# A change to a kernel

A Trainium2 kernel in raw Bass. Each change is traced through the code before it is run; then its result is given, and at the end why.

## The inputs

From the reference program:

~~~python
kernel_name = 'mk_gnn_resnorm_d4_gnn_r32_8bfa0f'
~~~

The reference program's inputs, by name, type and shape:

~~~text
x: float32 [3125, 64]
src: int32 [103125]
dst: int32 [103125]
edge_attr_32: float32 [103125, 32]
edge_weight: float32 [103125]
edge_weight1: float32 [103125, 1]
L0_gnn_W1: float32 [129, 64]
L0_gnn_b1: float32 [64]
L0_gnn_W2: float32 [64, 64]
L0_gnn_b2: float32 [64]
L1_gnn_We: float32 [32, 64]
L1_gnn_be: float32 [64]
L1_gnn_W1: float32 [64, 64]
L1_gnn_b1: float32 [64]
L1_gnn_W2: float32 [64, 64]
L1_gnn_b2: float32 [64]
L1_gnn_eps_gin: float32 []
L1_gnn_gamma: float32 [64]
L1_gnn_beta: float32 [64]
L2_gnn_layer_weights: float32 [4]
~~~

## The kernel

This version passes the check below. Parts that the changes do not touch are left out, as marked.

~~~python
from contextlib import ExitStack
import numpy as np
import concourse.bass as bass
from concourse import mybir
N, F, E, ED = 3125, 64, 103125, 32
P = 128
NB = -(-N // P)
NP = NB * P
SBE = 8 * P
NSB = -(-E // SBE)
EP = NSB * SBE
# ... lines 12 to 26 stand in the diff
SPAN = 47
FG = 80
# ... lines 29 to 33 left out
HALF = 96
# ... lines 35 to 37 left out
KTOT = K2 + K3
CORDER = [0, NCH] + list(range(1, NCH))
# ... lines 40 to 48 stand in the diff
NC_HT, NC_DEG, NC_LEAKY, NC_X2 = 11, 19, 24, 41
NCT_X1, NCT_H1, NCT_H2, NCT_DEG = 7, 14, 19, 24
NCA_H1, NCA_H2, NCA_ROOT = 7, 12, 13
DEGB = (4, 5, 6, 7, 0)
# ... lines 53 to 56 left out
def build(nc, x, src, dst, eattr, ew, ew1, W1_0, b1_0, W2_0, b2_0, We, be, W1_1, b1_1, W2_1, b2_1,
          eps_gin, gamma, beta, lw, xt, out):
    f32, i32, bf16 = mybir.dt.float32, mybir.dt.int32, mybir.dt.bfloat16
    ALU, ACT, AX = mybir.AluOpType, mybir.ActivationFunctionType, mybir.AxisListType.X
    ds = bass.ds
    ctx = ExitStack()
    with ctx:
        def sem(name):
            return ctx.enter_context(nc.semaphore(name))
# ... lines 66 to 68 left out
        def take(words):
            at = top[0]
            top[0] += words
            assert top[0] <= WORDS, (top[0], WORDS)
            return at
        def at(start, *shape, parts=P, part0=0):
            n = int(np.prod(shape))
            ap = arena[part0:part0 + parts, start:start + n]
            if len(shape) == 2:
                ap = ap.rearrange("p (a b) -> p a b", b=shape[1])
            if len(shape) == 3:
                ap = ap.rearrange("p (a b c) -> p a b c", b=shape[1], c=shape[2])
            return ap
        o_wres = take(RES * NCOL)
        o_w6 = take(STR * LASTW)
        o_iota = take(P)
        o_ident = take(P)
# ... lines 86 to 92 stand in the diff
        W6 = at(o_w6, STR, LASTW)
        iota = at(o_iota, P)
        ident = at(o_ident, P)
# ... lines 96 to 105 stand in the diff
        onesM = ones.to_broadcast([P, P])
# ... lines 107 to 114 stand in the diff
        o_oht = take(2 * 4 * P)
# ... lines 116 to 130 stand in the diff
        hiS = at(o_tab + TABW + SLICES * P // 2 + 2 * P, NSB)
        qtab0 = at(o_tab + TABW + SLICES * P // 2 + 2 * P + NSB, SLICES)
        assert TABW + SLICES * P // 2 + 2 * P + NSB + SLICES <= NT * 4 and NB * P == SLICES * PER
        G = at(o_g, 2, 8, FG)
        OH = at(o_oh, 2, 8, SPAN + 1)
        OHT = at(o_oht, 2, 4 * P, parts=2 * (SPAN + 1))
        QD = at(o_qd, 2, P, parts=2 * (SPAN + 1))
        EAT = at(o_oht, 2, 256)
        WEBD = at(o_qd, 256)
# ... lines 140 to 146 stand in the diff
        t = [o_wres]
        def tmp(words):
            a = t[0]
            t[0] += words
            assert t[0] <= o_iota
            return a
        dstN = at(tmp(SBE), SBE, parts=NROW).bitcast(i32)
        srcN = at(tmp(SBE), SBE, parts=NROW).bitcast(i32)
        ewN = at(tmp(SBE), SBE, parts=NROW)
# ... lines 156 to 176 stand in the diff
        iotaW = at(o_stage, NP)
        genB = [at(o_alo, NCOL), at(o_g, NCOL)]
# ... lines 179 to 183 left out
        gen_wn = [at(o_wrec + 8 + b, 1) for b in range(2)]
        gen_n = at(o_wrec + 10, 1)
        dcol = at(o_wrec, 8)
# ... lines 187 to 195 stand in the diff
        w1n = at(o_l1, F, parts=F)
        w2n = at(o_l1 + F, HALF, parts=F + 1)
        b1n = at(o_l1 + F + HALF, 1, parts=F)
# ... lines 199 to 211 left out
        accL = at(take(P), P)
# ... lines 213 to 216 left out
        banks = [ctx.enter_context(nc.psum_tensor(f"bank{i}", [P, CH], f32)) for i in range(8)]
        psW = [banks[0][:, 0:NB * PAIR], banks[1][:, 0:NB * PAIR]]
        psPre = [banks[2], banks[3]]
# ... lines 220 to 228 stand in the diff
        d_p = dram("d_p", [NP, F])
        d_q = dram("d_q", [NP, F])
        d_t1 = dram("d_t1", [NP, F])
        d_rec = dram("d_rec", [EPL, 4])
# ... lines 233 to 237 left out
        s.consts = sem("consts")
        s.ld_dst = sem("ld_dst")
        s.ld_src = sem("ld_src")
        s.ld_ew = sem("ld_ew")
        s.ld_ew1 = sem("ld_ew1")
        s.ld_xt = sem("ld_xt")
        s.ld_wts1 = sem("ld_wts1")
        s.ld_wtsq = sem("ld_wtsq")
# ... lines 246 to 252 stand in the diff
        s.ld_x = sem("ld_x")
        s.ld_wts = sem("ld_wts")
        s.st_p = sem("st_p")
        s.st_q = sem("st_q")
        s.prep_v = sem("prep_v")
# ... lines 258 to 263 stand in the diff
        s.wrec = two("wrec")
        s.pair_step = sem("pair_step")
        s.pair_v = two("pair_v")
# ... lines 267 to 292 left out
        s.bad = sem("bad")
# ... lines 294 to 331 left out
            return r
        R = [layer_signals(0), layer_signals(1)]
# ... lines 334 to 351 stand in the diff
                superblock(r, i, i // 2, i % 2, k, None if k is None else k // 2, None, i - NLOOP, None, i + 1 < NSB)
            if layer == 1 and quarter_end:
                quarter_end(NQ, None, None)
# ... lines 355 to 373 left out
        def start_rings(eng, names):
            for x in names:
                for each in x:
                    eng.sem_inc(each, 1)
        @block.sync
        def _(sp):
            sp.dma_start(dstN, dst.rearrange("(p e) -> p e", e=SBE)).then_inc(s.ld_dst, 16)
# ... lines 381 to 395 stand in the diff
                sp.wait_ge(r.add[b], h + 1)
                sp.dma_start(idx[:, b, :], rows(src, i)).then_inc(r.idx[b], 16)
                sp.dma_start(codes[:, b, :], d_code[ds(i, 1), :].to_broadcast([P, P])).then_inc(r.code[b], 16)
                if r is R[0]:
                    base = sp.value_load(base_row[0:1, ds(i, 1)], min_val=0, max_val=N - 1)
                    sp.wait_ge(s.st_q, 32)
                    sp.wait_ge(r.pre[b], h + 1)
                    for half in range(2):
                        sp.dma_start(QD[(SPAN + 1) * half:(SPAN + 1) * half + SPAN, b, F * half:F * half + F],
                                     d_q[ds(base, SPAN), :]).then_inc(r.qd[b], 16)
                else:
# ... lines 407 to 422 stand in the diff
            def general(r):
                with sp.Fori(0, NSB) as i:
# ... lines 425 to 427 left out
                    if r is R[1]:
# ... lines 429 to 434 stand in the diff
                sp.dma_start(genrec, d_rec[0:EP, :].rearrange("(p t) f -> p t f", t=NT)).then_inc(s.gen_rec, 16)
# ... lines 436 to 488 left out
        def _(pool):
            g = nc.gpsimd
            g.memset(ident, 0.0).then_inc(s.ident, 1)
            pool.wait_ge(s.ident, 1)
            g.affine_select(out=ident, in_=ident, compare_op=ALU.not_equal, fill=1.0, base=0,
                            pattern=[[-1, P]], channel_multiplier=1).then_inc(s.ident, 1)
# ... lines 495 to 503 stand in the diff
                pool.wait_ge(r.idx[b], 16 * (h + 1))
                pool.wait_ge(r.seg[b], h + 1)
                pool.nop(nofuse=True)
                for j in range(7):
                    g.indirect_dma_start(G[:, b, j, 0:F], None, table,
                                         bass.IndirectOffsetOnAxis(ap=idx[:, b, j:j + 1], axis=0)).then_inc(r.g[b], 16)
# ... lines 510 to 531 left out
        def _(v):
            d = nc.vector
            start_rings(v, [s.pair_v, [s.pair_step]] + [x for r in R for x in (r.agg, r.add, [r.m_agg])])
            V_IN = [0]
            def prep(ins):
# ... lines 537 to 597 stand in the diff
                return X[:, :, z, :, :].rearrange("p a r f -> p r a f")
            def rests(layer, whole, rest):
                v.wait_ge(s.tab, 5 * layer + 1)
                d.tensor_tensor(halves(rest), halves(whole), part(0), ALU.subtract).then_inc(s.tab, 1)
# ... lines 602 to 610 stand in the diff
                                rel[:, ds(8 * i, 8)].unsqueeze(2).to_broadcast([P, 8, SPAN]),
                                iotaP[:, 0:SPAN].unsqueeze(1).to_broadcast([P, 8, SPAN]), ALU.is_equal).then_inc(r.oh[b], 1)
                beside = OH[:, b][:, :, SPAN:SPAN + 1] if r is R[0] else G[:, b, :, F:F + 1]
                d.tensor_copy(beside, ewflat[:, ds(8 * i, 8)].unsqueeze(2)).then_inc(r.oh[b], 1)
            def source_one_hot(r, h, b):
                v.wait_ge(r.code[b], 16 * (h + 1))
                d.tensor_tensor(SOH, codes[:, b, :].unsqueeze(1).to_broadcast([P, SLICES, P]),
                                qtab.unsqueeze(2).to_broadcast([P, SLICES, P]), ALU.is_equal).then_inc(r.soh, 1)
            def select(r, i, h, b):
                v.wait_ge(r.y, i + 1)
                d.scalar_tensor_tensor(psY, iota[:, 0:SLICES].unsqueeze(2).to_broadcast([P, SLICES, F]), hiS[:, ds(i, 1)], psY,
                                       ALU.is_equal, ALU.mult).then_inc(r.sel, 1)
# ... lines 623 to 652 stand in the diff
                    pair_low(k, kh, b)
                select(r, i, h, b)
                v.wait_ge(r.sel, 2 * i + 2)
                v.wait_ge(r.pre[b], h + 1 + 1)
                v.wait_ge(r.g[b], 16 * 7 * (h + 1))
                rows_ = G[:, b, :, 0:F]
                d.tensor_tensor(rows_, psPre[b].rearrange("p (k f) -> p k f", f=F), rows_, ALU.add).then_inc(r.add[b], 1)
                hn, bn = following(h, b)
                if more:
                    one_hots(r, i + 1, hn, bn)
                    source_one_hot(r, hn, bn)
                if k is not None:
                    pair_outer(k, kh, b)
                v.wait_ge(r.seg[b], h + 1 + 1)
                v.wait_ge(r.agg[bn], hn + 1)
                cols = aggT[0:F + 1, ds(base, SPAN)]
                d.tensor_tensor(cols, psSeg[0:F + 1, P * b:P * b + SPAN], cols, ALU.add).then_inc(r.agg[b], 1)
            def ordered0():
                prep(d.tensor_copy(wcols, wcols0))
                prep(d.tensor_copy(iotaP, iota))
                for b in range(2):
                    prep(d.memset(G[:, b, :, F:F + 1], 1.0))
                prep(d.tensor_copy(qtab, qtab0))
# ... lines 676 to 682 stand in the diff
                d.tensor_scalar(gen_n, gen_n, 1.0, None, ALU.add).then_inc(s.gen_step, 1)
                with v.Fori(0, NT // 2) as h:
                    for b in range(2):
                        v.wait_ge(s.gen_mm[b], NT // 2 * n + h + 1)
# ... lines 687 to 694 left out
            def general(r):
                steps = 5 if r is R[0] else 3
                with v.Fori(0, NSB) as i:
# ... lines 698 to 715 left out
                    def chunk(c, w_):
                        for k in range(8):
                            v.wait_ge(r.m_mm[k % 2], 4 * (NCH + 1) * i + 4 * c + (k // 2 + 1))
                            d.tensor_tensor(genOH[k % 2][:, 0:w_], iotaW[:, ds(CH * c, w_)], dcol[:, k:k + 1].to_broadcast([P, w_]),
                                            ALU.is_equal).then_inc(r.m_oh[k % 2], 1)
# ... lines 721 to 723 left out
                        d.tensor_tensor(aggT[:, ds(CH * c, w_)], psSeg[:, 0:w_], aggT[:, ds(CH * c, w_)], ALU.add).then_inc(r.m_agg, 1)
# ... lines 725 to 730 stand in the diff
                d.memset(gen_n, -1.0).then_inc(s.gen_step, 1)
                blocks(v, gen_block)
                for b in range(2):
                    v.wait_ge(s.gen_mm[b], NB * (NT // 2) + 1)
# ... lines 735 to 914 left out
            assert cnt[0] == ND_OUT, cnt[0]
        @block.scalar
# ... lines 917 to 927 stand in the diff
                    act.dma_start(QD[row:row + 1, b, F * half:F * half + F], W1_0[2 * F:2 * F + 1, :]).then_inc(s.ld_wtsq, 16)
# ... lines 929 to 932 left out
            for g4 in range(7):
# ... lines 934 to 961 stand in the diff
                act.wait_ge(r.tr[b], h + 1 + 1)
                act.wait_ge(r.pre[b], h + 1)
                a.activation(OHT[:, b, :], psT[0:2 * (SPAN + 1), :], ACT.Copy).then_inc(r.trc[b], 1)
            def superblock(r, i, h, b, k, kh, q, mb, qh, more):
                act.wait_ge(r.add[b], h + 1 + 1)
                rows_ = G[:, b, :, 0:F]
                a.activation(rows_, rows_, ACT.Relu).then_inc(r.relu[b], 1)
                hn, bn = following(h, b)
                if more and r is R[0]:
                    product_copy(r, hn, bn)
                if k is not None:
                    act.wait_ge(s.pair_t[b], kh + 1 + 1)
                    prod = psW[b].rearrange("p (c j) -> p c j", j=PAIR)
                    if q is not None:
                        act.wait_ge(s.stg[q], 16 * qh + 16)
                        a.activation(Wres[:, :, ds(PAIR * k, PAIR)], prod[:, 0:RES, :], ACT.Copy).then_inc(s.pair_e[b], 1)
                        a.activation(stage[:, q, :, ds(PAIR * mb, PAIR)], prod[:, RES:NB, :], ACT.Copy).then_inc(s.pair_e[b], 1)
                    else:
                        a.activation(Wres[:, :, PAIR * k:PAIR * k + PAIR], prod[:, 0:RES, :], ACT.Copy).then_inc(s.pair_e[b], 1)
                        a.activation(W6[:, :, PAIR * mb:PAIR * mb + PAIR], prod[:, RES:NB, :], ACT.Copy).then_inc(s.pair_e[b], 1)
# ... lines 982 to 1066 left out
            norm(s.nd_v, ND_LN3 + 3, comb, gb, nsc, s.nd_a)
        @block.tensor
# ... lines 1069 to 1076 stand in the diff
                    pe.wait_ge(s.pq_c, g4 - 1)
                for n in range(4 * g4, min(4 * g4 + 4, NB)):
# ... lines 1079 to 1109 stand in the diff
                pe.wait_ge(r.oh[b], 2 * h + 2)
                for j in range(4):
                    last = t.transpose(psT[0:2 * (SPAN + 1), P * j:P * j + P],
                                       OH[:, b, 2 * j:2 * j + 2, :].rearrange("p k c -> p (k c)"), ident)
                last.then_inc(r.tr[b], 1)
            def products(r, h, b):
                pe.wait_ge(r.add[b], h + 1)
                if r is R[0]:
                    pe.wait_ge(r.trc[b], h + 1)
                    pe.wait_ge(r.qd[b], 32 * (h + 1))
                    for j in range(4):
                        last = t.matmul(psPre[b][:, P * j:P * j + P], OHT[:, b, P * j:P * j + P], QD[:, b, :], start=True, stop=True)
                else:
                    pe.wait_ge(r.ea[b], 16 * (h + 1))
                    for j in range(2):
                        last = t.matmul(psPre[b][:, 2 * P * j:2 * P * j + 2 * P], EAT[:, b, P * j:P * j + P], WEBD, start=True, stop=True)
# ... lines 1126 to 1132 left out
            def superblock(r, i, h, b, k, kh, q, mb, qh, more):
                hn, bn = following(h, b)
                if more and r is R[0]:
                    pe.wait_ge(r.trc[b], h + 1)
                    transposes(r, hn, bn)
                pe.wait_ge(r.relu[b], h + 1)
                pe.wait_ge(r.oh[b], 2 * h + 2)
                pe.wait_ge(r.agg[b], h + 1)
                for j in range(8):
                    last = t.matmul(psSeg[0:F + 1, P * b:P * b + SPAN], G[:, b, j, 0:F + 1], OH[:, b, j, 0:SPAN],
                                    start=j == 0, stop=j == 7)
                last.then_inc(r.seg[b], 1)
                if more:
                    products(r, hn, bn)
                    gather(r, i + 1)
                if k is not None:
# ... lines 1149 to 1166 stand in the diff
                    pe.wait_ge(s.pair_e[b], (NPAIR if layer else NLOOP) + 1)
            def gen_block(n, resident):
                pe.wait_ge(s.gen_out, (NCH + 1) * n + 1)
                def tiles(h, first, last_):
                    for b in range(2):
                        pe.wait_ge(s.gen_op[b], NT * n + 2 * h + 2)
                        for c in range(NCH + 1):
                            w_ = CH if c < NCH else LASTW
                            last = t.matmul(banks[c][:, 0:w_], genA[b], genB[b][:, CH * c:CH * c + w_],
# ... lines 1176 to 1319 left out
~~~

## The check

Each version is built for the chip and then run in the instruction-level simulator with its race detector on. The run must end, and the outputs must be finite and agree with the reference within bounds. A version can fail by a data race, a semaphore race, a deadlock, NaN or inf, wrong values, a read of memory that it has not written, or a refusal by the build. The simulator fills memory that was never written with NaN and refuses most reads of bytes that still belong to an earlier tile. The race detector takes semaphore waits and drains, with what follows from them, as order. Queue order serves between TensorE's matmuls and transposes, except in the row-tile case below; on another engine it does not order a compute instruction's write after an earlier compute instruction's read, whatever the distance. It also counts as data races, when nothing orders them, two engines on one PSUM bank and 32-partition quadrant, reads included; two matmuls from different row tiles of one tiling mode into one bank and quadrant; and two Pool instructions in which different Q7 cores both read or both write the same 16 partitions, the cores being counted from each operand's start partition. A wait on an engine's compute instruction covers its earlier compute instructions. Most reads of SBUF or PSUM bytes last written under another tensor's name are refused, padding included.

## Change 1, to the kernel above

~~~diff
--- before.py
+++ after.py
@@ -12,15 +12,21 @@
 NT = EP // P
 NROW = 16 * -(-NSB // 16)
 EPL = NROW * SBE
-WIN = 8
-PAIR = 2 * WIN
+WIN = 6
+STEP = 5
+PW = 3
+PAIR = 16
+LEAD = 4
 CH = 512
 NCH = N // CH
 LASTW = 64
 NCOL = NCH * CH + LASTW
 NPAIR = NCOL // PAIR
-NWIN = 2 * NPAIR
-TPW = 4
+NWIN = PW * NPAIR
+TPW = 2
+PT = PW * TPW
+WE = TPW * P
+WQ = NWIN // 6
 RES = 9
 STR = NB - RES
 QC = 128
@@ -40,9 +46,11 @@
 NPOS = NCH + 1
 NPIECE = NCH * NPC
 TINY = float(np.finfo(np.float32).tiny)
-C_ALL = 5
-V_BMIN, V_TMAX, V_CODE, V_WORST, V_REC, V_LO, V_ROWS = 6, 7, 13, 15, 21, 28, 29
-B_MIN, B_MAX, B_DST, B_WORST, B_EW, B_HI, B_LO = 1, 2, 3, 4, 5, 6, 7
+C_ALL = 7
+V_DST, V_MIN, V_OVER, V_BASE, V_REL, V_CODE, V_WORST = 1, 2, 3, 6, 8, 14, 15
+B_NEXT, B_MIN, B_DST, B_WORST, B_EW, B_HI = 1, 2, 3, 4, 5, 6
+L_HOLDS, L_ROW0, L_LOW, L_ROWS = 3, 4, 19, 21
+WARM = 12
 PER, SLICES, PARTS = 5 * P, 5, 3
 TABW = PARTS * NB * F // 2
 NB_Y, NB_X1, NB_WEBD = 5, 12, 15
@@ -86,7 +94,7 @@
         o_w1ab = take(P)
         o_w2 = take(HALF)
         o_be = take(F)
-        o_hi1 = take(2 * TPW * NB)
+        o_hi1 = take(PT * NB)
         o_small = take(111)
         o_lo = top[0]
         Wres = at(o_wres, RES, NCOL)
@@ -96,10 +104,10 @@
         w1ab = at(o_w1ab, P)
         w2p = at(o_w2, HALF)
         beB = at(o_be, F)
-        hi1 = at(o_hi1, 2 * TPW, NB)
+        hi1 = at(o_hi1, PT, NB)
         ones = at(o_small, 1)
-        edge8 = at(o_small + 1, 4, parts=NWIN // 4)
-        wcols0 = at(o_small + 25, PAIR)
+        first = at(o_small + 1, 6, parts=WQ)
+        wcols0 = at(o_small + 25, PW * WIN)
         first2 = at(o_small + 105, 2)
         flag = at(o_small + 107, 1, parts=1).bitcast(i32)
         worst = at(o_small + 108, 1, parts=1)
@@ -107,8 +115,8 @@
         o_xa = take(NB * F)
         o_agg = take(NP)
         o_stage = take(2 * STR * QC)
-        o_alo = take(2 * 2 * TPW * P)
-        o_outer = take(2 * 2 * TPW * NB * WIN)
+        o_alo = take(2 * PT * P)
+        o_outer = take(2 * PT * NB * WIN)
         o_tab = take(NT * 4)
         o_g = take(2 * 8 * FG)
         o_oh = take(2 * 8 * (SPAN + 1))
@@ -116,15 +124,15 @@
         o_qd = take(2 * P)
         o_rel = take(NSB * 8)
         o_ew = take(NSB * 8)
-        o_wrec = take(2 * 2 * TPW * 4)
+        o_wrec = take(2 * PT * 4)
         o_base = take(NSB)
         o_idx = take(2 * 8)
         o_lorow = take(NWIN)
         xa = at(o_xa, NB, F)
         aggT = at(o_agg, NP)
         stage = at(o_stage, 2, STR, QC)
-        alo = at(o_alo, 2, 2 * TPW, P)
-        outer = at(o_outer, 2, 2 * TPW, NB * WIN)
+        alo = at(o_alo, 2, PT, P)
+        outer = at(o_outer, 2, PT, NB * WIN)
         X = at(o_tab, TABW).bitcast(bf16).rearrange("p (a s r f) -> p a s r f", a=SLICES, s=PARTS, f=F)
         SOH = at(o_tab + TABW, SLICES * P // 2).bitcast(bf16).rearrange("p (a e) -> p a e", e=P)
         codes = at(o_tab + TABW + SLICES * P // 2, 2, P)
@@ -140,7 +148,7 @@
         rel = at(o_rel, NSB * 8)
         ewall = at(o_ew, NSB, 8)
         ewflat = at(o_ew, NSB * 8)
-        wrec = at(o_wrec, 2, 2 * TPW, 4)
+        wrec = at(o_wrec, 2, PT, 4)
         base_row = at(o_base, NSB, parts=1).bitcast(i32)
         idx = at(o_idx, 2, 8).bitcast(i32)
         lo_row = at(o_lorow, NWIN, parts=1).bitcast(i32)
@@ -156,21 +164,22 @@
         ew1N = at(tmp(SBE), SBE, parts=NSB)
         srcI = [at(tmp(SBE), SBE, parts=NROW).bitcast(i32) for _ in range(2)]
         rec = at(tmp(4 * SBE), SBE, 4, parts=NROW)
-        tmin = at(tmp(8), 8, parts=NROW)
-        tmax = at(tmp(8), 8, parts=NROW)
-        bmin = at(tmp(1), 1, parts=NROW)
-        over = at(tmp(18), 18, parts=NSB)
+        dstF = at(tmp(SBE), SBE, parts=NROW)
+        dstC = at(tmp(SBE), SBE, parts=NSB)
+        bits = at(tmp(SBE), SBE, parts=NSB)
+        over = at(tmp(6), 6, parts=NSB)
         bminD = at(tmp(NSB), NSB, parts=NSB)
-        tmaxD = at(tmp(NT), NSB, 8, parts=NSB)
-        tmaxB = at(tmp(NT), NT)
         bB = at(tmp(NSB), NSB)
-        WQ = NWIN // 4
-        below = at(tmp(NT), NT, parts=WQ)
-        lohi = at(tmp(8), 8, parts=WQ)
+        starts = at(tmp(NWIN), NWIN, parts=NSB)
+        above = at(tmp(NWIN), NWIN, parts=NSB)
+        holds = at(tmp(NWIN), NWIN, parts=NSB)
+        edges = at(tmp(2), 2, parts=NSB)
+        below = at(tmp(CH), CH, parts=WQ)
+        lohi = at(tmp(30), 30, parts=WQ)
         PQ = at(tmp(NB * P), NB, P)
         xT = at(tmp(NP), NP)
         rest0 = at(tmp(NB * F), NB, F)
-        rest1 = at(o_outer, NB, F)
+        rest1 = at(o_alo, NB, F)
         srcT = at(tmp(P), P, parts=NSB)
         hiT = at(tmp(P), P, parts=NSB)
         codeT = at(tmp(P), P, parts=NSB)
@@ -187,9 +196,10 @@
         wcol = at(o_wrec + 8, 8)
         genOH = [at(o_alo + CH * b, CH) for b in range(2)]
         w1c = at(o_oh, F)
-        lnA = at(o_outer, NB, F)
-        lnB = at(o_alo, NB, F)
-        lnS = at(o_outer + NB * F, 8, NB)
+        lnA = at(o_alo, NB, F)
+        lnB = at(o_alo + NB * F, NB, F)
+        lnS = at(o_oht, 8, NB)
+        assert 2 * NB * F <= o_tab - o_alo
         hT = at(o_stage, NP)
         h1T = at(o_tab, NP)
         o_l1 = o_g
@@ -220,9 +230,9 @@
         psT = banks[4]
         psSeg = banks[5]
         iotaP = banks[7][:, P:2 * P]
-        wcols = banks[7][:, 0:PAIR]
-        dsel = banks[7][:, PAIR:PAIR + 2 * TPW * WIN].rearrange("p (a b) -> p a b", b=WIN)
-        qtab = banks[7][:, PAIR + 2 * TPW * WIN:PAIR + 2 * TPW * WIN + SLICES]
+        wcols = banks[7][:, 0:PW * WIN]
+        dsel = banks[7][:, 32:32 + PT * WIN].rearrange("p (a b) -> p a b", b=WIN)
+        qtab = banks[7][:, 80:80 + SLICES]
         psY = banks[6][:, 0:SLICES * F].rearrange("p (r f) -> p r f", f=F)
         def dram(name, shape, dt=f32):
             return nc.dram_tensor(name, shape, dt, kind="Internal").ap()
@@ -246,7 +256,6 @@
         s.clear = sem("clear")
         s.ident = sem("ident")
         s.bc_t = sem("bc_t")
-        s.bc_c = sem("bc_c")
         s.ew_c = sem("ew_c")
         s.rec_c = sem("rec_c")
         s.hi_c = sem("hi_c")
@@ -258,6 +267,11 @@
         s.pq_t = sem("pq_t")
         s.pq_c = sem("pq_c")
         s.tab = sem("tab")
+        s.dst_c = sem("dst_c")
+        s.rec_v = sem("rec_v")
+        s.low_v = sem("low_v")
+        s.low_t = sem("low_t")
+        s.clear1 = sem("clear1")
         s.st_rec = sem("st_rec")
         s.st_code = sem("st_code")
         s.gen_rec = sem("gen_rec")
@@ -334,18 +348,23 @@
         block = ctx.enter_context(nc.Block())
         NLOOP = NCH // 2 * CH // PAIR
         NQ = NCH * CH // QC
-        def edge_loop(eng, layer, superblock, quarter_end=None):
+        def edge_loop(eng, layer, superblock, quarter_end=None, after=None):
             r = R[layer]
+            lead = 0 if layer else LEAD
+            for i in range(lead):
+                superblock(r, i, i // 2, i % 2, None, None, None, None, None, True)
+                if after:
+                    after(i)
             with eng.Fori(0, NLOOP // 16) as u:
                 for q in range(2):
                     with eng.Fori(0, 4) as m:
                         for b in range(2):
-                            h = 8 * u + 4 * q + m
-                            kh = h + layer * (NLOOP // 2)
+                            h = 8 * u + 4 * q + m + lead // 2
+                            kh = 8 * u + 4 * q + m + layer * (NLOOP // 2)
                             superblock(r, 2 * h + b, h, b, 2 * kh + b, kh, q, 2 * m + b, u + layer * (NLOOP // 16), True)
                     if quarter_end:
                         quarter_end(2 * u + q + layer * (NLOOP // 8), q, u + layer * (NLOOP // 16))
-            for i in range(NLOOP, NSB):
+            for i in range(lead + NLOOP, NSB):
                 k = i + NLOOP
                 if layer == 0 or k >= NPAIR:
                     k = None
@@ -381,15 +400,12 @@
             sp.dma_start(srcN, src.rearrange("(p e) -> p e", e=SBE)).then_inc(s.ld_src, 16)
             sp.dma_start(ewN, ew.rearrange("(p e) -> p e", e=SBE)).then_inc(s.ld_ew, 16)
             sp.dma_start(ew1N, ew1.rearrange("(p e) -> p e", e=SBE)[0:NSB, :]).then_inc(s.ld_ew1, 16)
-            for done, lo_, hi_ in ((4, 0, 16), (7, 16, NB)):
-                sp.wait_ge(s.pq_c, done)
-                sp.dma_start(d_p.rearrange("(a p) f -> p a f", p=P)[:, lo_:hi_, :], PQ[:, lo_:hi_, 0:F]).then_inc(s.st_p, 16)
-                sp.dma_start(d_q.rearrange("(a p) f -> p a f", p=P)[:, lo_:hi_, :], PQ[:, lo_:hi_, F:P]).then_inc(s.st_q, 16)
+            for to, cols, st in ((d_p, slice(0, F), s.st_p), (d_q, slice(F, P), s.st_q)):
+                for done, lo_, hi_ in ((4, 0, 16), (7, 16, NB)):
+                    sp.wait_ge(s.pq_c, done)
+                    sp.dma_start(to.rearrange("(a p) f -> p a f", p=P)[:, lo_:hi_, :], PQ[:, lo_:hi_, cols]).then_inc(st, 16)
             sp.wait_ge(s.prep_v, V_CODE)
             sp.dma_start(d_code, codeT).then_inc(s.st_code, 16)
-            sp.wait_ge(s.prep_v, V_REC)
-            sp.wait_ge(s.rec_c, 1)
-            sp.dma_start(d_rec.rearrange("(p e) f -> p e f", e=SBE), rec).then_inc(s.st_rec, 16)
             sp.wait_ge(s.flag, 1)
             sp.wait_ge(s.st_code, 16)
             def superblock(r, i, h, b, k, kh, q, mb, qh, more):
@@ -407,16 +423,23 @@
                     sp.wait_ge(r.pre[b], h + 1)
                     sp.dma_start(EAT[:, b, :], eattr[:, ds(256 * i, 256)]).then_inc(r.ea[b], 16)
                 if k is not None:
-                    sp.wait_ge(s.prep_v, V_ROWS)
+                    sp.wait_ge(s.low_v, L_ROWS)
                     sp.wait_ge(s.st_rec, 16)
-                    for w in range(2):
-                        lo = sp.value_load(lo_row[0:1, ds(2 * k + w, 1)], min_val=0, max_val=NT - TPW)
+                    for w in range(PW):
+                        lo = sp.value_load(lo_row[0:1, ds(PW * k + w, 1)], min_val=0, max_val=EP - WE)
                         if w == 0:
                             sp.wait_ge(s.pair_v[b], kh + 1)
                         sp.dma_start(wrec[:, b, w * TPW:(w + 1) * TPW, :],
-                                     d_rec.rearrange("(t p k) f -> t p k f", p=P // TPW, k=TPW)[ds(lo, TPW), :, :, :].rearrange("t p k f -> (t p) k f")).then_inc(s.wrec[b], 16)
+                                     d_rec[ds(lo, WE), :].rearrange("(p k) f -> p k f", k=TPW)).then_inc(s.wrec[b], 16)
+            def store_rec():
+                sp.wait_ge(s.rec_v, 4)
+                sp.wait_ge(s.rec_c, 2)
+                sp.dma_start(d_rec.rearrange("(p e) f -> p e f", e=SBE), rec).then_inc(s.st_rec, 16)
+            def after(i):
+                if i == 1:
+                    store_rec()
             def ordered0():
-                edge_loop(sp, 0, superblock)
+                edge_loop(sp, 0, superblock, None, after)
                 sp.wait_ge(R[0].oh[0], 2 * (NSB // 2 + 1))
                 sp.wait_ge(R[0].oh[1], 2 * (NSB // 2))
                 sp.wait_ge(R[0].pre[0], NSB // 2 + 1 + 1)
@@ -429,6 +452,7 @@
                         sp.dma_start(EAT[:, 0, :], eattr[:, ds(256 * i, 256)]).then_inc(r.m_ld, 16)
                 sp.wait_ge(r.m_agg, (NCH + 1) * NSB + 1)
             def general0():
+                store_rec()
                 sp.wait_ge(s.st_rec, 16)
                 sp.wait_ge(s.tab, 5)
                 sp.wait_ge(s.hi_c, 1)
@@ -495,9 +519,13 @@
             g.memset(ones, 1.0).then_inc(s.ident, 1)
             g.memset(at(o_qd, 2, P), 0.0).then_inc(s.clear, 1)
             g.iota(iota, pattern=[[1, P]], base=0, channel_multiplier=0, allow_small_or_imprecise_dtypes=True).then_inc(s.consts, 1)
-            g.iota(edge8, pattern=[[WIN, 4]], base=0, channel_multiplier=4 * WIN, allow_small_or_imprecise_dtypes=True).then_inc(s.consts, 1)
+            pool.wait_ge(s.ld_dst, 16)
+            g.tensor_scalar(dstC, dstN[0:NSB, :], float(N - 1), None, ALU.min).then_inc(s.dst_c, 1)
+            g.iota(first, pattern=[[PAIR, 2], [STEP, PW]], base=0, channel_multiplier=2 * PAIR, allow_small_or_imprecise_dtypes=True).then_inc(s.consts, 1)
+            g.iota(starts, pattern=[[PAIR, NPAIR], [STEP, PW]], base=0, channel_multiplier=0, allow_small_or_imprecise_dtypes=True).then_inc(s.consts, 1)
             g.iota(qtab0, pattern=[[P, SLICES]], base=0, channel_multiplier=1, allow_small_or_imprecise_dtypes=True).then_inc(s.consts, 1)
-            g.iota(wcols0, pattern=[[1, PAIR]], base=-PAIR, channel_multiplier=0, allow_small_or_imprecise_dtypes=True).then_inc(s.consts, 1)
+            g.memset(accL, 0.0).then_inc(s.consts, 1)
+            g.iota(wcols0, pattern=[[STEP, PW], [1, WIN]], base=-PAIR, channel_multiplier=0, allow_small_or_imprecise_dtypes=True).then_inc(s.consts, 1)
             g.memset(aggT, 0.0).then_inc(s.consts, 1)
             def superblock(r, i, h, b, k, kh, q, mb, qh, more):
                 table = d_p if r is R[0] else d_t1
@@ -537,61 +565,93 @@
                 V_IN[0] += 1
                 ins.then_inc(s.prep_v, 1)
                 v.wait_ge(s.prep_v, V_IN[0])
-            d.memset(w1ab[F:F + 1, :], 0.0).then_inc(s.clear, 1)
+            d.memset(w1ab[F:F + 1, :], 0.0).then_inc(s.clear1, 1)
             d.memset(w2p, 0.0).then_inc(s.clear, 1)
             d.memset(xT[F:F + 1, :], 1.0).then_inc(s.clear, 1)
             v.wait_ge(s.ld_dst, 16)
-            prep(d.tensor_copy(rec[:, :, 2], dstN))
-            dstF = rec[:, :, 2].rearrange("p (k e) -> p k e", e=P)
-            prep(d.tensor_reduce(tmin, dstF, AX, ALU.min))
-            prep(d.tensor_reduce(bmin, tmin, AX, ALU.min))
-            prep(d.tensor_reduce(tmax, dstF, AX, ALU.max))
-            prep(d.tensor_scalar(tmax, tmax, float(N - 1), None, ALU.min))
+            prep(d.tensor_copy(dstF, dstN))
+            assert V_IN[0] == V_DST
             v.wait_ge(s.ident, 3)
-            prep(d.tensor_scalar(bminD, ident[0:NSB, 0:NSB], bmin[0:NSB, :], None, ALU.mult))
-            assert V_IN[0] == V_BMIN
-            prep(d.tensor_tensor(tmaxD, tmax[0:NSB, :].unsqueeze(1).to_broadcast([NSB, NSB, 8]),
-                                 ident[0:NSB, 0:NSB].unsqueeze(2).to_broadcast([NSB, NSB, 8]), ALU.mult))
-            assert V_IN[0] == V_TMAX
+            line = dstF[0:NSB, :]
+            prep(d.tensor_scalar(bminD, ident[0:NSB, 0:NSB], line[:, 0:1], None, ALU.mult))
+            assert V_IN[0] == V_MIN
+            nxt = banks[4][0:NSB, 128:128 + WE]
+            last = SBE - WE
+            def unsorted(to, later, shift, earlier, bits_):
+                v.wait_ge(s.bad, to)
+                d.scalar_tensor_tensor(bits_, later, float(-shift), earlier, ALU.add, ALU.is_lt,
+                                       accum_out=over[:, to:to + 1]).then_inc(s.bad, 1)
+            d.scalar_tensor_tensor(bits[:, 1:SBE], line[:, 1:SBE], 0.0, line[:, 0:SBE - 1], ALU.add, ALU.is_lt,
+                                   accum_out=over[:, 0:1]).then_inc(s.bad, 1)
+            v.wait_ge(s.dst_c, 1)
+            unsorted(1, line[:, WE:SBE], WIN, dstC[:, 0:last], bits[:, 0:last])
+            v.wait_ge(s.bc_t, B_NEXT)
+            unsorted(2, nxt, WIN, dstC[:, last:SBE], bits[:, 0:WE])
+            d.scalar_tensor_tensor(over[:, 3:4], nxt[:, 0:1], 0.0, dstC[:, SBE - 1:SBE], ALU.add, ALU.is_lt).then_inc(s.bad, 1)
+            d.scalar_tensor_tensor(over[:, 4:5], line[:, 0:1], float(SPAN - 1), dstC[:, SBE - 1:SBE], ALU.add, ALU.is_lt).then_inc(s.bad, 1)
+            v.wait_ge(s.bad, 5)
+            prep(d.tensor_reduce(over[:, 5:6], over[:, 0:5], AX, ALU.max))
+            assert V_IN[0] == V_OVER
+            prep(d.tensor_copy(edges[:, 1:2], nxt[:, 0:1]))
+            v.wait_ge(s.bc_t, B_MIN)
+            prep(d.tensor_copy(base_row, banks[5][0:1, 0:NSB]))
+            prep(d.tensor_copy(bB, banks[5][:, 0:NSB]))
+            assert V_IN[0] == V_BASE
+            v.wait_ge(s.bc_t, B_DST)
+            for half in range(2):
+                prep(d.tensor_tensor(rel.rearrange("p (i k) -> p k i", k=8)[:, 4 * half:4 * half + 4, :],
+                                     banks[half][:, 0:4 * NSB].rearrange("p (k i) -> p k i", i=NSB),
+                                     bB.unsqueeze(1).to_broadcast([P, 4, NSB]), ALU.subtract))
+            assert V_IN[0] == V_REL
             v.wait_ge(s.ld_src, 16)
             prep(d.tensor_copy(srcT, srcN[0:NSB, :].rearrange("p (q k) -> p q k", k=8)[:, :, 7]))
             prep(d.tensor_scalar(hiT, srcT, float(PER), None, ALU.is_ge))
             for part in range(2, SLICES):
                 prep(d.scalar_tensor_tensor(hiT, srcT, float(PER * part), hiT, ALU.is_ge, ALU.add))
             prep(d.scalar_tensor_tensor(codeT, hiT, float(-PER), srcT, ALU.mult, ALU.add))
-            nxt = banks[4][0:NSB, 0:8]
-            hi_, lo_ = tmax[0:NSB, :], tmin[0:NSB, :]
-            v.wait_ge(s.bc_t, B_MIN)
-            d.scalar_tensor_tensor(over[:, 0:7], hi_[:, 0:7], 0.0, lo_[:, 1:8], ALU.add, ALU.subtract).then_inc(s.bad, 1)
-            d.scalar_tensor_tensor(over[:, 7:8], hi_[:, 7:8], 0.0, nxt[:, 0:1], ALU.add, ALU.subtract).then_inc(s.bad, 1)
-            d.scalar_tensor_tensor(over[:, 8:12], hi_[:, 0:4], float(WIN), lo_[:, 4:8], ALU.add, ALU.subtract).then_inc(s.bad, 1)
-            d.scalar_tensor_tensor(over[:, 12:16], hi_[:, 4:8], float(WIN), nxt[:, 0:4], ALU.add, ALU.subtract).then_inc(s.bad, 1)
-            d.scalar_tensor_tensor(over[:, 16:17], hi_[:, 7:8], float(1 - SPAN), bmin[0:NSB, :], ALU.add, ALU.subtract).then_inc(s.bad, 1)
-            v.wait_ge(s.bad, 5)
-            prep(d.tensor_reduce(over[:, 17:18], over[:, 0:17], AX, ALU.max))
-            assert V_IN[0] == V_WORST - 1 and V_CODE == V_WORST - 2
-            prep(d.tensor_copy(base_row, banks[4][0:1, 16:16 + NSB]))
-            prep(d.tensor_copy(bB, banks[4][:, 16:16 + NSB]))
+            assert V_IN[0] == V_CODE
             v.wait_ge(s.bc_t, B_WORST)
             prep(d.tensor_reduce(worst, banks[7][0:1, 0:NSB], AX, ALU.max))
+            assert V_IN[0] == V_WORST
             d.tensor_scalar(flag, worst, 0.0, None, ALU.is_gt).then_inc(s.flag, 1)
             v.wait_ge(s.flag, 1)
-            prep(d.tensor_scalar(srcI[0], srcN, P - 1, None, ALU.bitwise_and))
-            prep(d.tensor_copy(rec[:, :, 0], srcI[0]))
-            prep(d.tensor_scalar(srcI[1], srcN, 7, None, ALU.logical_shift_right))
-            prep(d.tensor_copy(rec[:, :, 1], srcI[1]))
-            assert V_IN[0] == V_REC
-            v.wait_ge(s.bc_t, B_DST)
-            for half in range(2):
-                prep(d.tensor_tensor(rel.rearrange("p (i k) -> p k i", k=8)[:, 4 * half:4 * half + 4, :],
-                                     banks[half][:, 0:4 * NSB].rearrange("p (k i) -> p k i", i=NSB),
-                                     bB.unsqueeze(1).to_broadcast([P, 4, NSB]), ALU.subtract))
-            v.wait_ge(s.consts, C_ALL)
-            v.wait_ge(s.bc_c, 2)
-            for q in range(4):
-                prep(d.tensor_scalar(below, tmaxB[0:WQ, :], edge8[:, q:q + 1], 0.0, ALU.is_lt, ALU.add, accum_out=lohi[:, q:q + 1]))
-            prep(d.tensor_scalar(lohi[:, 4:8], lohi[:, 0:4], float(NT - TPW), None, ALU.min))
-            assert V_IN[0] == V_LO
+            def records():
+                d.tensor_scalar(srcI[0], srcN, P - 1, None, ALU.bitwise_and).then_inc(s.rec_v, 1)
+                d.tensor_scalar(srcI[1], srcN, 7, None, ALU.logical_shift_right).then_inc(s.rec_v, 1)
+                v.wait_ge(s.rec_v, 2)
+                d.tensor_copy(rec[:, :, 0], srcI[0]).then_inc(s.rec_v, 1)
+                d.tensor_copy(rec[:, :, 1], srcI[1]).then_inc(s.rec_v, 1)
+            def low(ins):
+                V_LOW[0] += 1
+                ins.then_inc(s.low_v, 1)
+                v.wait_ge(s.low_v, V_LOW[0])
+            V_LOW = [0]
+            def after(i):
+                if i == 0:
+                    low(d.scalar_tensor_tensor(edges[:, 0:1], ident[0:NSB, 0:1], -4096.0, line[:, 0:1], ALU.mult, ALU.add))
+                    low(d.tensor_scalar(above, starts, edges[:, 0:1], None, ALU.is_gt))
+                    low(d.scalar_tensor_tensor(holds, starts, edges[:, 1:2], above, ALU.is_le, ALU.mult))
+                    assert V_LOW[0] == L_HOLDS
+                    records()
+                if i == 1:
+                    v.wait_ge(s.low_t, 1)
+                    low(d.tensor_copy(lohi[:, 0:6], banks[0][0:WQ, 0:6]))
+                    assert V_LOW[0] == L_ROW0
+                    for q in range(6):
+                        for half in range(2):
+                            v.wait_ge(s.low_t, 2 + 2 * q + half)
+                            low(d.tensor_scalar(below, banks[half][0:WQ, :], first[:, q:q + 1], 0.0, ALU.is_lt, ALU.add,
+                                                accum_out=lohi[:, 6 + 6 * half + q:7 + 6 * half + q]))
+                if i == 2:
+                    low(d.tensor_tensor(lohi[:, 18:24], lohi[:, 6:12], lohi[:, 12:18], ALU.add))
+                    low(d.scalar_tensor_tensor(lohi[:, 18:24], lohi[:, 0:6], float(SBE), lohi[:, 18:24], ALU.mult, ALU.add))
+                    low(d.tensor_scalar(lohi[:, 24:30], lohi[:, 18:24], float(-SBE), float(EP - WE), ALU.add, ALU.min))
+                    assert V_LOW[0] == L_LOW
+                    v.wait_ge(s.low_t, 14)
+                    for half in range(2):
+                        low(d.tensor_copy(lo_row.rearrange("p (a q) -> p q a", q=6)[:, 3 * half:3 * half + 3, :],
+                                          banks[half][0:1, 0:3 * WQ].rearrange("p (q a) -> p q a", a=WQ)))
+                    assert V_LOW[0] == L_ROWS
             def halves(x_):
                 return x_.rearrange("p (r a) f -> p r a f", a=SLICES)
             def part(z):
@@ -602,9 +662,7 @@
                 v.wait_ge(s.tab, 5 * layer + 3)
                 d.tensor_tensor(halves(rest), halves(rest), part(1), ALU.subtract).then_inc(s.tab, 1)
             rests(0, PQ[:, :, 0:F], rest0)
-            v.wait_ge(s.bc_t, B_LO)
-            prep(d.tensor_copy(lo_row.rearrange("p (a q) -> p q a", q=4), banks[7][0:1, 0:NWIN].rearrange("p (q a) -> p q a", a=WQ)))
-            assert V_IN[0] == V_ROWS
+            v.wait_ge(s.consts, C_ALL)
             def one_hots(r, i, h, b):
                 v.wait_ge(r.seg[b], h + 1)
                 d.tensor_tensor(OH[:, b, :, 0:SPAN],
@@ -623,30 +681,30 @@
                 v.wait_ge(r.sel, 2 * i + 1)
                 d.tensor_reduce(G[:, b, 7, 0:F], psY.rearrange("p r f -> p f r"), AX, ALU.add).then_inc(r.sel, 1)
             def pair_low(k, kh, b):
-                v.wait_ge(s.wrec[b], 32 * (kh + 1))
+                v.wait_ge(s.wrec[b], 16 * PW * (kh + 1))
                 v.wait_ge(s.pair_t[b], kh + 1)
                 w_ = wrec[:, b]
-                bc = lambda f, n: w_[:, :, f:f + 1].to_broadcast([P, 2 * TPW, n])
+                bc = lambda f, n: w_[:, :, f:f + 1].to_broadcast([P, PT, n])
                 hp, bp = following(kh, b)
                 v.wait_ge(s.pair_v[bp], hp + 1)
                 v.wait_ge(s.pair_step, 5 * k + 1)
                 d.tensor_scalar(wcols, wcols, float(PAIR), None, ALU.add).then_inc(s.pair_step, 1)
-                d.tensor_tensor(alo[:, b], bc(0, P), iotaP.unsqueeze(1).to_broadcast([P, 2 * TPW, P]), ALU.is_equal).then_inc(s.pair_step, 1)
-                d.tensor_tensor(hi1, bc(1, NB), iotaP[:, 0:NB].unsqueeze(1).to_broadcast([P, 2 * TPW, NB]), ALU.is_equal).then_inc(s.pair_step, 1)
+                d.tensor_tensor(alo[:, b], bc(0, P), iotaP.unsqueeze(1).to_broadcast([P, PT, P]), ALU.is_equal).then_inc(s.pair_step, 1)
+                d.tensor_tensor(hi1, bc(1, NB), iotaP[:, 0:NB].unsqueeze(1).to_broadcast([P, PT, NB]), ALU.is_equal).then_inc(s.pair_step, 1)
             def pair_outer(k, kh, b):
                 w_ = wrec[:, b]
-                bc = lambda f, n: w_[:, :, f:f + 1].to_broadcast([P, 2 * TPW, n])
+                bc = lambda f, n: w_[:, :, f:f + 1].to_broadcast([P, PT, n])
                 v.wait_ge(s.pair_step, 5 * k + 1 + 1)
-                d.tensor_tensor(dsel.rearrange("p (w t) j -> p w t j", w=2),
-                                w_[:, :, 2:3].rearrange("p (w t) o -> p w t o", w=2).to_broadcast([P, 2, TPW, WIN]),
-                                wcols.rearrange("p (w j) -> p w j", w=2).unsqueeze(2).to_broadcast([P, 2, TPW, WIN]),
+                d.tensor_tensor(dsel.rearrange("p (w t) j -> p w t j", w=PW),
+                                w_[:, :, 2:3].rearrange("p (w t) o -> p w t o", w=PW).to_broadcast([P, PW, TPW, WIN]),
+                                wcols.rearrange("p (w j) -> p w j", w=PW).unsqueeze(2).to_broadcast([P, PW, TPW, WIN]),
                                 ALU.is_equal).then_inc(s.pair_step, 1)
                 v.wait_ge(s.pair_step, 5 * k + 4 + 1)
                 d.tensor_tensor(dsel, dsel, bc(3, WIN), ALU.mult).then_inc(s.pair_step, 1)
                 v.wait_ge(s.pair_step, 5 * k + 5 + 1)
                 d.tensor_tensor(outer[:, b].rearrange("p t (c j) -> p t c j", j=WIN),
-                                hi1.unsqueeze(3).to_broadcast([P, 2 * TPW, NB, WIN]),
-                                dsel.unsqueeze(2).to_broadcast([P, 2 * TPW, NB, WIN]), ALU.mult).then_inc(s.pair_v[b], 1)
+                                hi1.unsqueeze(3).to_broadcast([P, PT, NB, WIN]),
+                                dsel.unsqueeze(2).to_broadcast([P, PT, NB, WIN]), ALU.mult).then_inc(s.pair_v[b], 1)
             def superblock(r, i, h, b, k, kh, q, mb, qh, more):
                 base = v.value_load(base_row[0:1, ds(i, 1)], min_val=0, max_val=N - 1)
                 if k is not None:
@@ -676,7 +734,7 @@
                 v.wait_ge(s.hi_c, 1)
                 one_hots(R[0], 0, 0, 0)
                 source_one_hot(R[0], 0, 0)
-                edge_loop(v, 0, superblock)
+                edge_loop(v, 0, superblock, None, after)
             def gen_block(n, resident):
                 steps = 2 * NT + 1
                 v.wait_ge(s.gen_step, steps * n + 1)
@@ -725,6 +783,7 @@
                     chunks(v, chunk)
                 v.wait_ge(r.m_agg, (NCH + 1) * NSB + 1)
             def general0():
+                records()
                 v.wait_ge(s.gen_iota, 1)
                 v.wait_ge(s.gen_rec, 16)
                 v.wait_ge(s.ld_wts, WTS)
@@ -917,11 +976,12 @@
         def _(act):
             a = nc.scalar
             start_rings(act, [s.pair_e, [s.gen_out]])
-            act.dma_start(xT[0:F, :], xt).then_inc(s.ld_xt, 16)
-            act.wait_ge(s.clear, 4)
             act.dma_start(w1ab[0:F, 0:F], W1_0[0:F, :]).then_inc(s.ld_wts1, 16)
             act.dma_start(w1ab[0:F, F:P], W1_0[F:2 * F, :]).then_inc(s.ld_wts1, 16)
+            act.wait_ge(s.clear1, 1)
             act.dma_start(w1ab[F:F + 1, F:P], b1_0.rearrange("(o f) -> o f", o=1)).then_inc(s.ld_wts1, 16)
+            act.dma_start(xT[0:F, :], xt).then_inc(s.ld_xt, 16)
+            act.wait_ge(s.clear, 3)
             for b in range(2):
                 for half in range(2):
                     row = (SPAN + 1) * half + SPAN
@@ -934,28 +994,27 @@
                 n = min(4, NB - 4 * g4)
                 act.wait_ge(s.pq_t, g4 + 1)
                 a.activation(PQ[:, 4 * g4:4 * g4 + n, :].rearrange("p a f -> p (a f)"), banks[2 + g4 % 2][:, 0:P * n], ACT.Copy).then_inc(s.pq_c, 1)
-            act.wait_ge(s.ld_ew, 16)
-            a.activation(rec[:, :, 3], ewN, ACT.Copy).then_inc(s.rec_c, 1)
             def cast(z, from_):
                 a.activation(X[:, :, z, :, :].rearrange("p a r f -> p r a f"), from_.rearrange("p (r a) f -> p r a f", a=SLICES),
                              ACT.Copy).then_inc(s.tab, 1)
             act.wait_ge(s.pq_c, 7)
             cast(0, PQ[:, :, 0:F])
-            act.wait_ge(s.bc_t, B_MAX)
-            for half in range(2):
-                a.activation(tmaxB[:, half * (NT // 2):half * (NT // 2) + NT // 2], banks[5 + half][:, 0:NT // 2], ACT.Copy).then_inc(s.bc_c, 1)
             act.wait_ge(s.bc_t, B_EW)
             for half in range(2):
                 a.activation(ewall.rearrange("p i k -> p k i")[:, 4 * half:4 * half + 4, :],
                              banks[2 + half][:, 0:4 * NSB].rearrange("p (k i) -> p k i", i=NSB), ACT.Copy).then_inc(s.ew_c, 1)
             act.wait_ge(s.bc_t, B_HI)
-            a.activation(hiS, banks[4][:, 0:NSB], ACT.Copy).then_inc(s.hi_c, 1)
+            a.activation(hiS, banks[5][:, 0:NSB], ACT.Copy).then_inc(s.hi_c, 1)
             def casts(layer, rest):
                 act.wait_ge(s.tab, 5 * layer + 2)
                 cast(1, rest)
                 act.wait_ge(s.tab, 5 * layer + 4)
                 cast(2, rest)
             casts(0, rest0)
+            act.wait_ge(s.prep_v, V_DST)
+            a.activation(rec[:, :, 2], dstF, ACT.Copy).then_inc(s.rec_c, 1)
+            act.wait_ge(s.ld_ew, 16)
+            a.activation(rec[:, :, 3], ewN, ACT.Copy).then_inc(s.rec_c, 1)
             act.dma_start(xa, x.rearrange("(a p) f -> p a f", p=P)).then_inc(s.ld_x, 16)
             act.dma_start(beB, be.rearrange("(o f) -> o f", o=1).to_broadcast([P, F])).then_inc(s.ld_wts, 16)
             def product_copy(r, h, b):
@@ -1069,8 +1128,21 @@
         def _(pe):
             t = nc.tensor
             start_rings(pe, [s.pair_t, s.gen_mm] + [x for r in R for x in ((r.pre, r.tr, r.seg, r.m_mm) if r is R[0] else (r.pre, r.seg, r.m_mm))])
+            pe.wait_ge(s.ident, 3)
+            for _ in range(WARM):
+                t.transpose(banks[6][:, 0:P], ident, ident)
+            pe.wait_ge(s.prep_v, V_DST)
+            t.matmul(banks[4][0:NSB, 128:128 + WE], ident[0:NROW, 1:NSB + 1], dstF[:, 0:WE], start=True, stop=True).then_inc(s.bc_t, 1)
+            pe.wait_ge(s.prep_v, V_MIN)
+            t.matmul(banks[5][:, 0:NSB], onesM[0:NSB, :], bminD, start=True, stop=True).then_inc(s.bc_t, 1)
+            def by_edge(bank, rows_, sem_):
+                for k in range(8):
+                    last = t.transpose(banks[bank + k // 4][:, NSB * (k % 4):NSB * (k % 4) + NSB],
+                                       rows_.rearrange("p (q k) -> p k q", k=8)[:, k, :], ident[0:NSB, 0:NSB])
+                last.then_inc(sem_, 1)
+            by_edge(0, dstF[0:NSB, :], s.bc_t)
             pe.wait_ge(s.ld_xt, 16)
-            pe.wait_ge(s.clear, 4)
+            pe.wait_ge(s.clear, 3)
             pe.wait_ge(s.ld_wts1, WTS1)
             for g4 in range(7):
                 if g4 >= 2:
@@ -1079,31 +1151,13 @@
                     last = t.matmul(banks[2 + g4 % 2][:, P * (n % 4):P * (n % 4) + P], xT[0:F + 1, P * n:P * n + P],
                                     w1ab[0:F + 1, :], start=True, stop=True)
                 last.then_inc(s.pq_t, 1)
-            pe.wait_ge(s.prep_v, V_BMIN)
-            t.matmul(banks[4][0:NSB, 0:8], ident[0:NROW, 1:NSB + 1], tmin, start=True, stop=True)
-            t.matmul(banks[4][:, 16:16 + NSB], onesM[0:NSB, :], bminD, start=True, stop=True).then_inc(s.bc_t, 1)
-            pe.wait_ge(s.prep_v, V_TMAX)
-            for half in range(2):
-                last = t.matmul(banks[5 + half][:, 0:NT // 2], onesM[0:NSB, :],
-                                tmaxD.rearrange("p i k -> p (i k)")[:, half * (NT // 2):half * (NT // 2) + NT // 2], start=True, stop=True)
-            last.then_inc(s.bc_t, 1)
-            def by_edge(bank, rows_, sem_):
-                for k in range(8):
-                    last = t.transpose(banks[bank + k // 4][:, NSB * (k % 4):NSB * (k % 4) + NSB],
-                                       rows_.rearrange("p (q k) -> p k q", k=8)[:, k, :], ident[0:NSB, 0:NSB])
-                last.then_inc(sem_, 1)
-            by_edge(0, rec[0:NSB, :, 2], s.bc_t)
-            pe.wait_ge(s.prep_v, V_WORST - 1)
-            t.transpose(banks[7][0:1, 0:NSB], over[:, 17:18], ident[0:NSB, 0:NSB]).then_inc(s.bc_t, 1)
+            pe.wait_ge(s.prep_v, V_OVER)
+            t.transpose(banks[7][0:1, 0:NSB], over[:, 5:6], ident[0:NSB, 0:NSB]).then_inc(s.bc_t, 1)
             pe.wait_ge(s.ld_ew1, 16)
             pe.wait_ge(s.pq_c, 7)
             by_edge(2, ew1N, s.bc_t)
-            pe.wait_ge(s.prep_v, V_WORST + 1)
-            t.transpose(banks[4][:, 0:NSB], hiT, ident[0:NSB, 0:NSB]).then_inc(s.bc_t, 1)
-            pe.wait_ge(s.prep_v, V_LO)
-            for q in range(4):
-                last = t.transpose(banks[7][0:1, WQ * q:WQ * q + WQ], lohi[:, 4 + q:5 + q], ident[0:WQ, 0:WQ])
-            last.then_inc(s.bc_t, 1)
+            pe.wait_ge(s.prep_v, V_CODE)
+            t.transpose(banks[5][:, 0:NSB], hiT, ident[0:NSB, 0:NSB]).then_inc(s.bc_t, 1)
             pe.wait_ge(s.ld_wtsq, WTSQ)
             def transposes(r, h, b):
                 hp, bp = (h, 1) if b == 0 else (h + 1, 0)
@@ -1149,18 +1203,36 @@
                     pe.wait_ge(s.pair_v[b], kh + 1 + 1)
                     pe.wait_ge(s.pair_e[b], 2 * kh + 1)
                     prod = psW[b].rearrange("p (c j) -> p c j", j=PAIR)
-                    for w in range(2):
+                    for w in range(PW):
                         for j in range(TPW):
-                            last = t.matmul(prod[:, :, WIN * w:WIN * w + WIN], alo[:, b, TPW * w + j, :],
+                            last = t.matmul(prod[:, :, STEP * w:STEP * w + WIN], alo[:, b, TPW * w + j, :],
                                             outer[:, b, TPW * w + j, :].rearrange("p (c j) -> p c j", j=WIN), start=j == 0, stop=j == TPW - 1)
                     last.then_inc(s.pair_t[b], 1)
+            def after(i):
+                each = lambda x_, q: x_.rearrange("p (a q) -> p q a", q=6)[:, q, :]
+                if i == 0:
+                    pe.wait_ge(s.low_v, L_HOLDS)
+                    for q in range(6):
+                        last = t.matmul(banks[0][0:WQ, q:q + 1], each(above, q), ones[0:NSB, :], start=True, stop=True)
+                    last.then_inc(s.low_t, 1)
+                if i == 1:
+                    for q in range(6):
+                        for half in range(2):
+                            pe.wait_ge(s.low_v, L_ROW0 + (2 * (q - 1) + half + 1 if q else 0))
+                            t.matmul(banks[half][0:WQ, :], each(holds, q), dstF[0:NSB, CH * half:CH * half + CH],
+                                     start=True, stop=True).then_inc(s.low_t, 1)
+                if i == 2:
+                    pe.wait_ge(s.low_v, L_LOW)
+                    for q in range(6):
+                        last = t.transpose(banks[q // 3][0:1, WQ * (q % 3):WQ * (q % 3) + WQ], lohi[:, 24 + q:25 + q], ident[0:WQ, 0:WQ])
+                    last.then_inc(s.low_t, 1)
             def ordered(layer):
                 if layer == 0:
                     transposes(R[layer], 0, 0)
                 products(R[layer], 0, 0)
                 pe.wait_ge(s.tab, 5 * layer + 5)
                 gather(R[layer], 0)
-                edge_loop(pe, layer, superblock)
+                edge_loop(pe, layer, superblock, None, None if layer else after)
                 pe.wait_ge(R[layer].agg[0], NSB // 2 + 1 + 1)
                 pe.wait_ge(R[layer].agg[1], NSB // 2 + 1)
                 for b in range(2):
~~~

### Trace

1. Hunks in order.
- Constants: three windows of 6 columns (STEP 5) per 16-column pair, TPW 2, PT 6, WE 256, NWIN 588, WQ 98, LEAD 4; new V_/B_/L_ counts.
- Arena: `hi1`, `alo` (1536 words), `outer` (1800), `wrec` (48) shrink; `first`, `wcols0` and `lo_row` grow.
- Temporaries: `dstF`, `dstC`, `bits`, `starts`, `above`, `holds`, `edges`, `below`, `lohi`. `rest1` moves to `o_alo`; `lnA`/`lnB` to `o_alo`; `lnS` to `o_oht`.
- Bank 7 columns are repacked. Semaphores `dst_c`, `rec_v`, `low_v`, `low_t`, `clear1` are added and `bc_c` is removed.
- `edge_loop` gets four lead superblocks and `after`.
- SP: reordered stores, new window loads, `store_rec`. Pool: `dstC`, `first`, `starts`, `accL`.
- Vector: new checks, `records`, `after`, pair shapes. ACT: reordered loads, `rec` columns 2 and 3.
- PE: warm-up, early matmuls, `after`, three windows.

2. Space. N=3125, NB=25, NSB=101, NROW=112, EP=103424, NPAIR=196. The printed temporaries total 10240 up to `rec`, then 3072+6+101+101+1764+2+512+30 = 15828. PQ, xT and rest0 bring 23828 and srcT, hiT and codeT 24212, under 28224+1024. `genB[0]` needs 3136 of 1536+1800=3336 words; LN needs 3200. Both fit. Bank 7: wcols 0-17, dsel 32-67, qtab 80-84, iotaP from 128, all disjoint.

3. Preparation counts. `prep`: dstF 1, bminD 2, over 3, edges 4, base_row 5, bB 6, rel 7-8, srcT 9, hiT 10-13, codeT 14, worst 15. These match V_DST through V_WORST. `bc_t`: next 1, min 2, dst 3, worst 4, ew 5, hi 6; these match. `consts` has seven increments against `C_ALL = 7`. `clear` has three (QD, w2p, xT) and `clear1` one. `ident` reaches 3 before PE warm-up reads `ident`.

4. Banks in preparation. Bank 4 `nxt` is copied before the one-hots that `transposes` waits on. Bank 5 holds the bases, read by prep 6; PE overwrites it with hiT after `V_CODE` 14. ACT's read raises `hi_c`, on which `ordered0` waits before the first one-hot, and psSeg waits on that one-hot. Banks 0 and 1 are read at preps 7-8, before `low_v` can reach 3. Warm-up on bank 6 is read by nobody and followed next by later PE writes in queue order.

5. Sorting checks. `bits` is rewritten after `s.bad` 1, then 2, and the reduce waits for 5. `dst[i+256] - 6 < dst[i]` flags a window of six nodes holding more than 256 edges. Could the padding trip it? The old test already used clipped maxima plus 8 against unclipped padding, so its size is not newly critical; a set flag leads to the general path. `records()` and `store_rec()` are called there too.

6. Window positions. `above` is true for rows whose first destination is below the start, with row 0 forced by -4096; `holds` picks the last such row. Count c plus the elements below gives 1024*(c-1)+count. Start 0 gives row 0, count 0, position 0. Start 3130 gives about 103125, below EP-WE=103168. `first` is 32a + 16(q//3) + 5(q%3), the start of window 6a+q. `lo_row` is written as `(a q)` and read at 3k+w, so the order agrees.

7. `after` handshakes. `low_v`: 3, then 4, twelve more to 16, three to 19, two to 21. `low_t`: 1, then 13, then 14. PE matmul (q=1, half=0) waits for 5, the reduction of (0,0), while Vector may read bank 1 for (0,1), a different bank. Last trip (5,1) waits 4+8+2=14, the reduction of (4,1). No collision. Each `after(i)` follows superblock i on both engines, and SP's `store_rec` follows its superblock 1 loads, so Vector's superblock 0 can finish. No cycle appears.

8. Lead loop. Layer 0: h starts at 2, i runs 4..99 with k 0..95, then i=100. Layer 1: i 0..95 takes k 96..191, i 96..99 takes 192..195. The `wrec` wait is 48*(kh+1), matching three DMAs of 16. psW in banks 0 and 1 is first written in superblock 4, after `low_v` 21 through SP, `wrec` and `pair_v`.

9. Overlapping windows. Window 0 writes columns 0-5 and window 1 writes 5-10. Column 5 is overwritten by the `start` matmul of window 1, which sees all its edges, then accumulated by j=1. The Trainium skill's PSUM page makes a first matmul overwrite and later ones add where the bit is set; the earlier window is finished, so clearing bits costs nothing. Values hold.

10. `rest1 = at(o_alo, NB, F)`. It covers words 0..1599 from `o_alo`; `alo[0]` covers 0..767 of the same bytes. By name, and by `rest1` being the counterpart of `rest0`, it serves layer 1 (that call is left out). There Vector raises `tab` to 9 with the last subtraction, and ACT then runs `act.wait_ge(s.tab, 5 * layer + 4)` and `cast(2, rest)`, reading `rest1` and raising `tab` to 10. Who holds Vector back from overwriting it?

11. Layer 1, superblock 0, k=96: Vector calls `pair_low` before `select`. `pair_low` writes `alo[:, 0]` after waits on `wrec[0]`, `pair_t[0]` (layer 0's products), `pair_v` and `pair_step`. None follows `tab` 10. `pe.wait_ge(s.tab, 5 * layer + 5)` orders PE's gather, and Vector meets that only at `v.wait_ge(r.y, i + 1)` inside `select`, after the write. `wrec[0]` comes from SP, whose printed waits in layer 1's `superblock` (`add`, `pre`, `low_v`, `st_rec`, `pair_v`) do not include `tab` either.

12. Was it ordered before? `rest1` sat in `outer`, written by `pair_outer`, which follows `select` and therefore `r.y` and `tab` 10. The move removes that order. Vector's entry to layer 1 is left out, so a wait there could still close this; no printed line does.

13. `lnS` at `o_oht` shares bytes with EAT, which SP fills for layer 1 after `r.pre`. Whether a norm runs between the layers, and SP's entry waits, are left out. This is a second possible race of the same kind.

14. Weighing. Counts, banks, window arithmetic and handshakes close. The fault met first on the printed lines is ACT's read of `rest1` against Vector's write of `alo[0]` at the start of layer 1, unordered on any schedule unless a hidden wait covers it. The `lnS` overlap ranks second. The forecast is a data race, with real doubt because of the hidden entry lines.

Verdict before the run: it fails with a data race (chance of passing: 45 in 100).

### Result

The version passed the check. It also gave the right result on a Trainium2 chip.

## Why change 1 passed

A near version failed with a data race:

~~~text
PsumBankConflict: PSUM bank conflict (core 0): DVE READ(bank4) and the earlier PE WRITE(bank4) both use PSUM bank 4, partitions 0-31, and nothing orders them: the earlier instruction is PE instruction #14 and engine DVE is only synchronized with PE instructions through #13.
Prior Instruction I-5866 :  PE Matmult wait:S[prep_v]>=2 out=[dt.float32@bank4_set:[[512, 128], [1, 101]]] in=[dt.float32@arena_set+13318:[[53200, 101], [1, 101]], dt.float32@arena_set+29942:[[53200, 101], [0, 128]]] start_tensor_calc=True stop_tensor_calc=True tile_size=(128, 128) tile_position=(0, 0)  update:S[bc_t]++1
[cut]
~~~

From that version to this one (the hunks that bear on the fault; 3 others are left out):

~~~diff
--- before.py
+++ after.py
@@ -592,7 +593,8 @@
             prep(d.tensor_reduce(over[:, 5:6], over[:, 0:5], AX, ALU.max))
             assert V_IN[0] == V_OVER
+            prep(d.tensor_copy(edges[:, 1:2], nxt[:, 0:1]))
             v.wait_ge(s.bc_t, B_MIN)
-            prep(d.tensor_copy(base_row, banks[4][0:1, 0:NSB]))
-            prep(d.tensor_copy(bB, banks[4][:, 0:NSB]))
+            prep(d.tensor_copy(base_row, banks[5][0:1, 0:NSB]))
+            prep(d.tensor_copy(bB, banks[5][:, 0:NSB]))
             assert V_IN[0] == V_BASE
             v.wait_ge(s.bc_t, B_DST)
@@ -1134,5 +1135,5 @@
             t.matmul(banks[4][0:NSB, 128:128 + WE], ident[0:NROW, 1:NSB + 1], dstF[:, 0:WE], start=True, stop=True).then_inc(s.bc_t, 1)
             pe.wait_ge(s.prep_v, V_MIN)
-            t.matmul(banks[4][:, 0:NSB], onesM[0:NSB, :], bminD, start=True, stop=True).then_inc(s.bc_t, 1)
+            t.matmul(banks[5][:, 0:NSB], onesM[0:NSB, :], bminD, start=True, stop=True).then_inc(s.bc_t, 1)
             def by_edge(bank, rows_, sem_):
                 for k in range(8):
~~~

The tightest place is the early PE work. `nxt` lives in `banks[4]`, columns from 128, and Vector reads it after `v.wait_ge(s.bc_t, B_NEXT)`, a count of 1. The next matmul waits only for `V_MIN`, `prep_v` 2, which is reached before those reads, so nothing orders it against them. What keeps this right is its target: `t.matmul(banks[5][:, 0:NSB], ...)`.

The near version wrote `banks[4][:, 0:NSB]`. Twelve warm-up transposes and the `nxt` matmul are PE instructions 1 to 13, so the bases are #14. The message shows `prep_v>=2`, a bank 4 output and Vector synchronized only through #13. The Vector read is likely the one in `unsorted(2, nxt, ...)`. Disjoint columns do not help: the rule, in the message and in the Trainium skill's PSUM page, goes by bank and 32-partition quadrant, reads included.

Bank 5 is safe in turn. `base_row` and `bB` wait for `B_MIN` and finish at prep 6, and the hiT transpose waits for `V_CODE`, 14. The `edges[:, 1:2]` copy is now prep 4, before the one-hots that release `transposes` into bank 4. The diff adds this line, and where the near version made the copy is not printed; a copy after those one-hots would likely be a second conflict.

The trace in hindsight. Steps 10 to 12 built the forecast on `rest1 = at(o_alo, NB, F)` against Vector's write of `alo[:, 0]` in layer 1. The overlap of 768 words is real, but both the call that uses `rest1` and Vector's entry to layer 1 are unprinted. Step 12 noted that a wait there could close it, yet step 14 ranked it as the fault met first, so an open question became a finding. The pass shows that the simulator found neither this race nor step 13's `lnS` overlap in the passing version; which line orders them is not visible.

Step 4 traced `nxt` only against the one-hots and `transposes`. It never set `nxt` against the bases matmul beside it, gated only by `pe.wait_ge(s.prep_v, V_MIN)`. The printed `banks[5]` target closes that pair, so this was an omission and not an error. The sums, window positions and handshake counts in steps 2, 3 and 6 to 8 recount correctly.

To carry over. When small PE results are moved earlier, list for each PSUM bank every reader still pending when the next matmul's wait is met; disjoint columns of one bank and quadrant give no protection. An overlap whose ordering lines are unprinted is an open question, not a ranked fault.
